# A change to a kernel

A Trainium2 kernel in raw Bass. Each change is traced through the code before it is run; then its result is given, and at the end why.

## The inputs

The reference program's inputs, by name, type and shape:

~~~text
x: float32 [4, 512, 128]
ctx_1024: float32 [4, 32, 128]
L0_attn_gate_w: float32 [128, 1, 7]
L0_attn_gate_b: float32 [128]
L0_attn_cand_w: float32 [128, 1, 7]
L0_attn_cand_b: float32 [128]
L0_attn_log_decay: float32 [128]
L0_attn_out_w: float32 [128, 128]
L0_attn_out_b: float32 [128]
L0_attn_norm_w: float32 [128]
L0_xattn_ln1_g: float32 [128]
L0_xattn_ln1_b: float32 [128]
L0_xattn_ln2_g: float32 [128]
L0_xattn_ln2_b: float32 [128]
L0_xattn_Wq: float32 [128, 1024]
L0_xattn_Wkv: float32 [128, 2048]
L0_xattn_Wo: float32 [1024, 128]
L0_ffn_Wq: float32 [128, 128]
L0_ffn_bq: float32 [128]
L0_ffn_Wk: float32 [128, 128]
L0_ffn_bk: float32 [128]
L0_ffn_Wv: float32 [128, 128]
L0_ffn_bv: float32 [128]
L0_ffn_Wo: float32 [128, 128]
L0_ffn_bo: float32 [128]
L0_ffn_router_w: float32 [128, 1]
L0_ffn_router_b: float32 [1]
L0_ffn_W1: float32 [4, 128, 512]
L0_ffn_b1: float32 [4, 512]
L0_ffn_W2: float32 [4, 512, 128]
L0_ffn_b2: float32 [4, 128]
L0_ffn_ln1_g: float32 [128]
L0_ffn_ln1_b: float32 [128]
L0_ffn_ln2_g: float32 [128]
L0_ffn_ln2_b: float32 [128]
L1_attn_norm1_w: float32 [128]
L1_attn_norm2_w: float32 [128]
L1_attn_conv_w: float32 [128, 4]
L1_attn_conv_b: float32 [128]
L1_attn_wq: float32 [128, 128]
L1_attn_wk: float32 [128, 128]
L1_attn_wv: float32 [128, 128]
L1_attn_wb: float32 [128, 16]
L1_attn_wa: float32 [128, 16]
L1_attn_wo: float32 [128, 128]
L1_attn_wg: float32 [128, 345]
L1_attn_wu: float32 [128, 345]
L1_attn_wd: float32 [345, 128]
L1_xattn_Wq: float32 [128, 128]
L1_xattn_bq: float32 [128]
L1_xattn_Wk: float32 [128, 128]
L1_xattn_bk: float32 [128]
L1_xattn_Wv: float32 [128, 128]
L1_xattn_bv: float32 [128]
L1_xattn_Wo: float32 [128, 128]
L1_xattn_bo: float32 [128]
L1_ffn_ln1_w: float32 [128]
L1_ffn_ln2_w: float32 [128]
L1_ffn_wqkv: float32 [192, 128]
L1_ffn_wo: float32 [128, 128]
L1_ffn_gate_w: float32 [8, 128]
L1_ffn_w13: float32 [8, 512, 128]
L1_ffn_w2: float32 [8, 128, 256]
~~~

## The kernel

This version passes the check below. Parts that the changes do not touch are left out, as marked.

~~~python
from contextlib import ExitStack
import numpy as np
import concourse.bass as bass
from concourse import mybir
ALU = mybir.AluOpType
ACT = mybir.ActivationFunctionType
AX = mybir.AxisListType
F32 = mybir.dt.float32
I32 = mybir.dt.int32
BF16 = mybir.dt.bfloat16
B, T, D = 4, 512, 128
H, HD = 16, 8
XH, XD = 16, 64
S = 32
# ... lines 15 to 18 left out
E1, C1 = 8, 2
FI, FC = 345, 3
FW = FI // FC
TAPS, CTAPS = 7, 4
PV_AT = 7
BL = 4
# ... lines 25 to 31 stand in the diff
QK_AT = (1, 3)
VEC = {}
for _n, _w in (("gate_w", 7), ("cand_w", 7), ("gate_b", 1), ("cand_b", 1), ("log_decay", 1), ("out_b", 1),
               ("norm_w", 1), ("x_ln1_g", 1), ("x_ln1_b", 1), ("x_ln2_g", 1), ("x_ln2_b", 1), ("f_bq", 1),
               ("f_bk", 1), ("f_bo", 1), ("router_b", 1), ("f_b1", 16), ("f_b2", 4), ("f_ln1_g", 1),
               ("f_ln1_b", 1), ("f_ln2_g", 1), ("f_ln2_b", 1), ("norm1_w", 1), ("norm2_w", 1), ("conv_w", 4),
               ("conv_b", 1), ("c_bq", 1), ("c_bk", 1), ("c_bv", 1), ("c_bo", 1), ("m_ln1_w", 1), ("m_ln2_w", 1),
               ("eps_attn", 1), ("eps5", 1), ("eps6", 1), ("four", 1), ("head_mask", 16), ("tie_rank", 32)):
    VEC[_n] = (sum(w for _, w in VEC.values()), _w)
NVEC = sum(w for _, w in VEC.values())
GROUPS = {
    "wA": (("out_w", 128), ("ident", 128), ("ones", 128)),
    "wB": (("Wq", 1024), ("Wkv", 2048), ("Wo", 1024)),
# ... lines 45 to 51 stand in the diff
           ("cos", 512), ("sin", 512), ("causal", 128), ("sel", 1024)),
    "wM1": (("w13", 4096), ("w2", 2048)),
}
def program(nc, xT, ctxT, vecs, groups, out, stages=6):
    ctx = ExitStack()
    with ctx:
# ... lines 58 to 60 left out
        def sem(name):
            if name not in sem_of:
                sem_of[name] = ctx.enter_context(nc.semaphore(name))
            return sem_of[name]
        vec = sb("vec", NVEC)
        x_cur = sb("x_cur", B * T).rearrange("p (b t) -> p b t", b=B)
        x_aux = sb("x_aux", B * T).rearrange("p (b t) -> p b t", b=B)
        cent = sb("cent", B * T).rearrange("p (b t) -> p b t", b=B)
        dev = sb("dev", B * T).rearrange("p (b t) -> p b t", b=B)
# ... lines 70 to 72 left out
        width = {g: sum(w for _, w in cols) for g, cols in GROUPS.items()}
        reg1 = sb("reg1", max(width["wB"], width["wD"]))
        reg2 = sb("reg2", max(width["wM0"], width["wM1"]))
# ... lines 76 to 78 left out
        wt = {}
# ... lines 80 to 87 left out
        ps = ctx.enter_context(nc.psum_tensor("ps", [128, 8, 512], F32))
# ... lines 89 to 100 left out
        class Norm:
            count = 0
# ... lines 103 to 111 left out
            def pe(self, e):
                def mean(n):
                    src, _, w, slot = self.chunks[n]
                    e.wait_ge(*self.ready[n])
                    if self.first >= 1:
                        e.wait_ge(sem("norm_done"), self.first)
                    e.matmul(ps[:, slot, 0:w], ones, src, start=True, stop=True).then_inc(sem("norm_mean"), 1)
                def var(n):
                    src, _, w, slot = self.chunks[n]
                    if not self.mean and self.first >= 1:
                        e.wait_ge(sem("norm_done"), self.first)
                    e.wait_ge(sem("norm_sq"), self.first + n + 1)
# ... lines 124 to 131 left out
            def act(self, e):
                if self.other_table:
                    e.preload_act_table_set("natural_log_exp_and_others")
                for n, (src, _, w, slot) in enumerate(self.chunks):
                    e.wait_ge(sem("norm_var"), self.first + n + 1)
                    e.activation(self.tmp(dev, n), ps[:, 4 + slot, 0:w], ACT.Ln,
                                 bias=v(self.eps)).then_inc(sem("norm_ln"), 1)
                    e.wait_ge(sem("norm_ln"), self.first + n + 1)
                    e.activation(self.tmp(dev, n), self.tmp(dev, n), ACT.Exp, scale=-0.5).then_inc(sem("norm_dev"), 1)
# ... lines 141 to 143 left out
            def dve_squares(self, e):
                for n, (src, dst, w, slot) in enumerate(self.chunks):
                    c = src
                    if self.mean:
                        c = self.tmp(cent, n)
                        e.wait_ge(sem("norm_mean"), self.first_mean + n + 1)
                        e.tensor_tensor(c, src, ps[:, slot, 0:w], ALU.subtract).then_inc(sem("norm_cent"), 1)
# ... lines 151 to 153 left out
                    if self.first:
                        e.wait_ge(sem("norm_done"), self.first)
                    e.tensor_tensor(self.tmp(dev, n), c, c, ALU.mult).then_inc(sem("norm_sq"), 1)
            def dve_scale(self, e):
                for n, (src, dst, w, slot) in enumerate(self.chunks):
                    c = self.tmp(cent, n) if self.mean else src
                    e.wait_ge(sem("norm_dev"), self.first + n + 1)
                    if self.gain is None:
                        e.tensor_tensor(dst, c, self.tmp(dev, n), ALU.mult).then_inc(sem("norm_done"), 1)
# ... lines 163 to 165 left out
                    else:
# ... lines 167 to 170 left out
                        e.tensor_scalar(dst, self.tmp(cent, n), v(self.bias), None,
                                        ALU.add).then_inc(sem("norm_done"), 1)
            def done(self, n):
                return sem("norm_done"), self.first + n + 1
        mean_count, scaled_count = [0], [0]
        def make_norm(*a, **k):
            n = Norm(*a, **k)
            n.first_mean, n.scaled = mean_count[0], scaled_count[0]
            if n.mean:
                mean_count[0] += len(n.chunks)
            if n.bias is not None:
                scaled_count[0] += len(n.chunks)
            return n
        def batches(src, dst):
            return [(src[:, b, :], dst[:, b, :], T, b) for b in range(B)]
        def counted(name, base=0, step=1):
            return [(sem(name), base + step * (b + 1)) for b in range(B)]
# ... lines 188 to 198 left out
        def load_first(e):
            for g in ("wB", "wC", "wM0", "wE", "wF"):
                e.dma_start(place[g][:, 0:width[g]], groups[g]).then_inc(sem("load_" + g), 16)
        P = TAPS // 2
# ... lines 203 to 211 left out
        def load_x(e):
# ... lines 213 to 215 left out
            e.dma_start(x_cur[:, :, :], xT).then_inc(sem("load_x"), 16)
            e.dma_start(ctx_in[:, :], ctxT).then_inc(sem("load_ctx"), 16)
        sp_steps += [load_x, load_first]
        n_ctx = make_norm([(ctx_in[:, :], ctx_ln[:, :], B * S, 3)], [(sem("load_ctx"), 16)], gain="x_ln1_g",
                          bias="x_ln1_b", other_table=True)
        def b1_dve(e):
# ... lines 222 to 226 left out
            for n, (acc, w, b0) in enumerate(((cand, "cand_w", 0), (gate, "gate_w", PB))):
                for k in range(TAPS):
# ... lines 229 to 231 left out
                    else:
                        e.wait_ge(sem(f"tap{n}"), k)
                        e.scalar_tensor_tensor(out=acc[:, b0:, :], in0=src, scalar=v(w, k), in1=acc[:, b0:, :],
                                               op0=ALU.mult, op1=ALU.add).then_inc(sem(f"tap{n}"), 1)
            n_ctx.dve_squares(e)
            e.wait_ge(sem("load_x"), 16)
            for b in range(B):
# ... lines 239 to 241 left out
                e.tensor_tensor_scan(hid[:, b, :], decay.to_broadcast([128, T]), gate[:, b, :], 0.0, ALU.mult,
                                     ALU.add).then_inc(sem("b1_scan"), 1)
            for b in range(B):
                e.wait_ge(sem("b1_proj"), b + 1)
                e.scalar_tensor_tensor(out=y1[:, b, :], in0=ps[:, b, :], scalar=v("out_b"), in1=x_cur[:, b, :],
                                       op0=ALU.add, op1=ALU.add).then_inc(sem("b1_y"), 1)
# ... lines 248 to 267 left out
        def b1_pe(e):
# ... lines 269 to 279 left out
            for b in range(B):
# ... lines 281 to 283 left out
                e.matmul(ps[:, b, :], wt["out_w"], hid[:, b, :], start=True, stop=True).then_inc(sem("b1_proj"), 1)
# ... lines 285 to 290 left out
        def residual(name, k, prev):
            def f(e):
                for b in range(B):
                    e.wait_ge(*prev.done(b))
                    e.tensor_tensor(x_aux[:, b, :], x_aux[:, b, :], x_cur[:, b, :], ALU.add).then_inc(sem(name), 1)
# ... lines 296 to 300 left out
        if stages >= 2:
# ... lines 302 to 480 left out
            def b2_act(e):
                def v_copy(b, j, bank, count):
                    k, a = divmod(j, 2)
                    e.wait_ge(sem("v_proj"), count + 1)
# ... lines 485 to 487 left out
                def exp(P, r):
# ... lines 489 to 491 left out
                    at_ = 2 * P % 4 + r
                    e.activation(prob_of(P, r).rearrange("p (a k) -> p a k", a=2), score_banks(r), ACT.Exp,
                                 bias=x_neg[:, at_:at_ + 1], accum_out=x_sums[:, at_:at_ + 1]).then_inc(sem("exp_done"), 1)
# ... lines 495 to 521 left out
            def b2_dve(e):
# ... lines 523 to 530 left out
                def normalise(P):
                    at_ = 2 * P % 4
# ... lines 533 to 582 left out
            def b2_pool(e):
                e.wait_ge(*b1_done)
                for n in range(XP):
# ... lines 586 to 589 left out
                    for r in range(2):
                        at_ = T * (1 - r)
# ... lines 592 to 598 left out
            n = make_norm(batches(x_aux, x_cur), [(sem("bank7_read"), at7["out", b]) for b in range(B)])
            add_norm(n)
            final = n
        def narrow(nth, src, src_ready, dst, tag, load, wq, wk, wv, wo, bias_v=None, rope=None):
# ... lines 603 to 656 left out
            def pe(e):
                e.wait_ge(sem("load_" + load), 16)
                mats = [wt[w] for w in ([wq, rope[0], wk, rope[1]] if rope else [wq, wk])]
                def qk(b, j):
                    if b:
                        e.wait_ge(*src_ready[b])
                        e.wait_ge(b7_read, at7["qk", b, j] - 1)
# ... lines 664 to 667 left out
                def pv(n_):
# ... lines 669 to 676 left out
                    for j in range(4):
                        i = e.matmul(ps[32 * j:32 * j + 32, 5, q0:T], vv[:, b % 2, p, G % 4 * 4 + j, :],
                                     p_t[:, n_ % 2 * 4 + j, q0:T], start=(p == 0), stop=(p == 3),
                                     skip_group_check=True)
                    i.then_inc(part_done, 1)
                def out(b):
                    e.wait_ge(ot_done, batches_0 + b + 1)
                    e.wait_ge(b7_read, at7["out", b, 0] - 1)
                    e.matmul(ps[:, 7, :], wt[wo], ot, start=True, stop=True).then_inc(written, 1)
                for j in range(NQ):
                    qk(0, j)
                for step in range(STEPS):
                    G, u = step // 16, step % 16
                    if G < NG:
# ... lines 691 to 696 left out
                        i = e.matmul(ps[:, step % S1, 0:keys(u)], q_pack[pack][0:ROWS, h, q * 128:q * 128 + 128],
                                     k_pack[pack][0:ROWS, h, 0:keys(u)], start=True, stop=not causal,
                                     skip_group_check=True)
# ... lines 700 to 704 left out
                    if 0 <= m < 16 * NG:
# ... lines 706 to 715 left out
                        i = e.matmul(ps[:, S1 + m % S2, q0:T], k_pack[pack][0:ROWS + 3, h, k * 128:k * 128 + 128],
                                     q_pack[pack][0:ROWS + 3, h, q0:T], start=True, stop=not causal,
                                     skip_group_check=True)
# ... lines 719 to 747 left out
            def act(e):
# ... lines 749 to 751 left out
                for step in range(STEPS):
                    G, u = step // 16, step % 16
                    if u == 7 and 1 <= G <= NG:
# ... lines 755 to 757 left out
                        e.copy(m_sb[:, (G - 1) % 2, :], ps[0:12, 6, :]).then_inc(m_copied, 1)
# ... lines 759 to 771 left out
            def split(e, b, which):
                for step in range(4):
                    for w in which:
                        s_, base = (split_q, split_k)[w], 4 * b
# ... lines 776 to 781 left out
                        else:
                            e.wait_ge(s_, base + step)
# ... lines 784 to 789 left out
                        i.then_inc(s_, 1)
            def dve(e):
                def qk(b, j):
                    e.wait_ge(written, at7["qk", b, j])
# ... lines 794 to 796 left out
                    bank = ps[:, 7 if b else 4 + j, :]
                    if rope:
# ... lines 799 to 801 left out
                        if j % 2:
                            e.wait_ge(b7_read, at7["qk", b, j])
                            e.tensor_tensor(dev[:, j - 1, :], dev[:, j - 1, :], dev[:, j, :],
                                            ALU.add).then_inc(qk_ready, 1)
                    else:
# ... lines 807 to 811 left out
                        e.wait_ge(b7_read, at7["qk", b, j])
# ... lines 813 to 829 left out
                for step in range(STEPS):
# ... lines 831 to 838 left out
                    if 0 <= g < NG:
# ... lines 840 to 845 left out
                        if r == 1:
# ... lines 847 to 849 left out
                            e.reciprocal(rs, turned[:, g % 2, :, HD]).then_inc(rs_done, 1)
# ... lines 851 to 856 left out
                    if G % 4 == 1 and G // 4 < B and u == 0:
# ... lines 858 to 864 left out
                        if bias_v:
                            bias = wt[bias_v].rearrange("p (h d) -> p h d", h=H).unsqueeze(1).to_broadcast(
                                [128, 4, H, HD])
                            e.tensor_tensor(out_v, in_v, bias, ALU.add).then_inc(b7_read, 1)
# ... lines 869 to 872 left out
            def pool(e):
# ... lines 874 to 878 left out
                e.memset(vv[:, :, :, :, HD:HD + 1].rearrange("p a k h n -> p (a k h) n"), 1.0).then_inc(vv_set, 1)
                def split_max(G):
                    base = 4 * G
# ... lines 882 to 886 left out
                    e.wait_ge(m_split, base + 1)
                    e.tensor_tensor(m_rest, m_t, pad[:, 0], ALU.subtract).then_inc(m_split, 1)
                    e.wait_ge(m_split, base + 2)
                    e.tensor_copy(pad[:, 1], m_rest).then_inc(m_split, 1)
                    e.wait_ge(m_split, base + 3)
                    e.tensor_tensor(pad[:, 2], m_rest, pad[:, 1], ALU.subtract).then_inc(m_split, 1)
                def combine(g):
# ... lines 894 to 896 left out
                    e.tensor_tensor(comb[:, :, 8 * (g % 4):8 * (g % 4) + 8], turned[:, g % 2, :, 0:HD],
                                    rs.unsqueeze(2).to_broadcast([128, 16, HD]), ALU.mult).then_inc(comb_done, 1)
# ... lines 899 to 911 left out
            def sp(e):
                for b in range(B):
# ... lines 914 to 927 left out
                    if b == 0:
                        e.wait_ge(ones_set, nth + 1)
                        for a in range(2):
                            e.dma_start(k_pack[a][ROWS:ROWS + 3, :, :],
                                        ones_row.unsqueeze(1).to_broadcast([3, H, T])).then_inc(ones_rows, 16)
# ... lines 933 to 938 left out
        if stages >= 3:
# ... lines 940 to 993 left out
            def moe_dve(e):
# ... lines 995 to 1022 left out
                for b in range(B):
                    if b + 1 < B:
                        masks(b + 1)
                    if b == 0:
                        e.wait_ge(sem("load_wF"), 16)
                        link(e, e.tensor_copy(wt_bf[:, 128:256], wt["causal"]))
                    total(b)
            def moe_sp(e):
# ... lines 1031 to 1038 stand in the diff
            pe_steps.append(moe_pe)
            act_steps.append(moe_act)
            pool_steps.append(moe_pool)
            dve_steps.append(moe_dve)
            sp_steps.append(moe_sp)
            n = make_norm(batches(x_aux, x_aux), counted("b3_sum"), gain="f_ln2_g", bias="f_ln2_b")
# ... lines 1045 to 1049 left out
        def gated(tag, per, rows, src, src_done, w_gate, w_up, w_down, act_r, weight=None, load=None, weight_ready=None,
                  extra=None):
            s_up, s_silu, s_prod, s_down = (sem(f"{tag}_{x}") for x in ("up", "silu", "prod", "down"))
# ... lines 1053 to 1110 left out
                        e.tensor_tensor(act_r[:, n % 4, :], act_r[:, n % 4, :], weight(b, i),
                                        ALU.mult).then_inc(s_in, 1)
            pe_steps.append(pe)
            act_steps.append(act)
            dve_steps.append(dve)
            if weight:
# ... lines 1117 to 1150 stand in the diff
            n = make_norm([(x_cur[:, b, :], xp[:, b, PADW:], T, b) for b in range(B)],
# ... lines 1152 to 1160 stand in the diff
            def split_i(x):
                return x.rearrange("p (i b n) -> p i b n", i=BL, b=B)
            def tokens_by_i(x):
                return x.rearrange("p b (n i) -> p i b n", i=BL)
            def b4_pe(e):
                e.wait_ge(sem("load_wD"), 16)
                e.wait_ge(sem("b4_xc"), 1)
                def proj(w, bank, b):
                    e.matmul(ps[:, bank, :], wt[w], x_aux[:, b, :], start=True, stop=True).then_inc(sem("b4_proj"), 1)
# ... lines 1170 to 1188 left out
                for b in range(B):
                    e.wait_ge(sem("b4_square"), B + b + 1)
                    e.matmul(ps[:, 4 + b, :], wt["head_one"], q_sq[:, b * T:b * T + T], start=True,
                             stop=True).then_inc(sem("b4_sum"), 1)
                e.wait_ge(sem("b4_dve_read"), 2)
# ... lines 1194 to 1200 stand in the diff
                    if g >= 2:
                        e.wait_ge(sem("b4_picked"), g - 1)
                    for b in range(B):
                        rhs = source(b)
                        cols_ = rhs.shape[1] if len(rhs.shape) == 2 else rhs.shape[1] * rhs.shape[2]
                        i = e.matmul(ps[32 * b:32 * b + 32, 6 + g % 2, 0:cols_], matrix, rhs, start=True, stop=True)
                    i.then_inc(sem("b4_pick"), 1)
                def whole(x):
                    return lambda b: split_i(x)[:, :, b, :]
                pick_k = [wt["pick_k"][:, d * 32:d * 32 + 32] for d in range(HD)]
                pick_v = [wt["pick_v"][:, j * 32:j * 32 + 32] for j in range(4)]
                e.wait_ge(sem("b4_ready"), READY["ke"])
                pick(GAMMA, pick_k[0], lambda b: split_i(g_gamma)[:, BL - 1, b, :])
                for d in range(HD):
                    pick(KE + d, pick_k[d], whole(g_ke))
                e.wait_ge(sem("b4_ready"), READY["w"])
                for d in range(HD):
                    pick(WW + d, pick_k[d], whole(g_w))
# ... lines 1219 to 1230 stand in the diff
                e.wait_ge(sem("b4_proj"), B)
                e.activation(split_i(g_alpha), tokens_by_i(ps[:, 0:B, :]), ACT.Sigmoid,
                             bias=v("four")).then_inc(sem("b4_act_read"), 1)
                e.wait_ge(sem("b4_proj"), 2 * B)
                e.activation(split_i(g_beta), tokens_by_i(ps[:, B:2 * B, :]), ACT.Sigmoid).then_inc(sem("b4_act_read"), 1)
                e.preload_act_table_set("natural_log_exp_and_others")
                for n_, (sq, r, first) in enumerate(((k_sq, r_k, 2 * B), (q_sq, r_q, 4 * B))):
                    for b in range(B):
                        e.wait_ge(sem("b4_proj"), first + b + 1)
                        e.activation(sq[:, b * T:b * T + T], ps[:, b, :], ACT.Square).then_inc(sem("b4_square"), 1)
                    for b in range(B):
# ... lines 1242 to 1245 left out
                        e.activation(x, x, ACT.Exp, scale=-0.5).then_inc(sem("b4_rlen"), 1)
                def picked(g):
                    bank = ps[:, 6 + g % 2, :]
                    full = bank.rearrange("p (i n) -> p i n", i=BL)
                    e.wait_ge(sem("b4_pick"), g + 1)
                    if g == GAMMA:
                        i = e.copy(gamma, bank[:, 0:NB])
                    elif g < WW:
                        i = e.copy(k_end[:, :, g - KE].rearrange("p (n i) -> p i n", i=BL), full)
# ... lines 1255 to 1269 stand in the diff
                        e.activation(rank1[:, n_ % 2, js, :, BL], hist[:, n_, js, :], ACT.Copy,
                                     scale=gamma[:, n_:n_ + 1]).then_inc(carry[a], 1)
                    if n_ < PICKS - QK:
                        picked(QK + n_)
            def b4_dve(e):
# ... lines 1275 to 1290 left out
                for i in range(1, BL):
                    o = e.tensor_tensor(g_[:, i, :], g_[:, i - 1, :], a_[:, i, :], ALU.mult)
                    if i == BL - 1:
                        o.then_inc(sem("b4_ready"), 1)
# ... lines 1295 to 1306 left out
                e.scalar_tensor_tensor(out=split_i(g_u), in0=tokens_by_i(ps[:, B:2 * B, :]), scalar=-1.0,
                                       in1=split_i(g_beta), op0=ALU.mult, op1=ALU.mult).then_inc(sem("b4_dve_read"), 1)
                e.wait_ge(sem("b4_ready"), READY["gamma"])
                link(e, e.tensor_tensor(g_w, g_z, g_gamma, ALU.mult))
                for s_ in range(1, BL):
                    if s_ > 1:
# ... lines 1313 to 1319 stand in the diff
                                tokens_by_i(r_q.rearrange("p (b t) -> p b t", b=B)), ALU.mult).then_inc(sem("b4_dve_read"), 1)
                e.tensor_tensor(g_ke, g_k, g_to_end, ALU.mult).then_inc(sem("b4_ready"), 1)
                e.wait_ge(sem("b4_dve_read"), 2)
                e.tensor_tensor(g_gq, g_q, g_gamma, ALU.mult).then_inc(sem("b4_ready"), 1)
                e.wait_ge(sem("b4_prod"), BL - 1)
                for x in (g_w, g_u):
# ... lines 1326 to 1332 stand in the diff
                            if i == s_ == BL - 1:
                                o.then_inc(sem("b4_ready"), 1)
                                e.wait_ge(sem("b4_ready"), READY["w" if x is g_w else "u"])
                            else:
                                link(e, o)
                for s_ in range(BL):
                    w = (BL - s_) * M
# ... lines 1340 to 1347 stand in the diff
                e.wait_ge(sem("b4_solved"), 1)
                e.wait_ge(sem("b4_picked"), QK)
                k4, y4 = (x.rearrange("p (n i) d -> p n i d", i=BL) for x in (k_end, y))
                for n_ in range(NB):
                    ch = n_ // CB
                    if n_ % CB == 0:
                        e.wait_ge(sem("b4_vset"), ch + 1)
                    if n_ == 2 * CB:
                        e.wait_ge(sem("b4_picked"), PICKS)
                    slot = n_ % (2 * CB)
                    for a, js in enumerate(halves):
                        if n_:
                            e.wait_ge(state[a], n_)
                        e.tensor_tensor(terms[:, slot, :, js, 0:HD],
                                        y4[:, n_, :, 0:HD].unsqueeze(2).to_broadcast([128, BL, 2, HD]),
                                        hist[:, n_, js, :].unsqueeze(1).to_broadcast([128, BL, 2, HD]),
                                        ALU.mult).then_inc(scan[a], 1)
                    for a, js in enumerate(halves):
# ... lines 1366 to 1414 stand in the diff
                        e.wait_ge(scan[a], 3 * CB * (ch - 1))
                    for i in range(BL):
                        o = e.tensor_copy(terms[:, ch % 2 * CB:(ch % 2 + 1) * CB, i, :, HD],
                                          y[:, ch * CB * BL + i:(ch + 1) * CB * BL:BL, HD:12])
                    o.then_inc(sem("b4_vset"), 1)
                e.wait_ge(sem("b4_solved"), 1)
# ... lines 1421 to 1447 stand in the diff
            pool_steps.append(b4_pool)
# ... lines 1449 to 1455 stand in the diff
                link(e, e.tensor_tensor(x_aux[:, b, :], ps[:, 4 + b % 2, :], x_aux[:, b, :], ALU.add))
                return e.tensor_tensor(x_aux[:, b, :], x_aux[:, b, :], x_cur[:, b, :], ALU.add)
            gated("b4f", FC, FW, hn, [n.done(b) for b in range(B)],
                  lambda i: wt["wg"][:, i * FW:(i + 1) * FW], lambda i: wt["wu"][:, i * FW:(i + 1) * FW],
                  lambda i: wt["wd"][0:FW, i * 128:(i + 1) * 128], act4, extra={"total": b4_total})
# ... lines 1461 to 1463 left out
        if stages >= 5:
# ... lines 1465 to 1471 left out
            oc = c(2 * T).rearrange("p (a t) -> p a t", a=2)
# ... lines 1473 to 1475 left out
            def b5_pe(e):
# ... lines 1477 to 1479 left out
                e.matmul(ps[:, 4, 0:B * S], wt["c_Wk"], ctx_in[:, :], start=True, stop=True).then_inc(sem("b5_proj"), 1)
# ... lines 1481 to 1485 left out
                for b in range(B):
                    e.matmul(ps[:, b, :], wt["c_Wq"], x_cur[:, b, :], start=True, stop=True).then_inc(sem("b5_proj"), 1)
# ... lines 1488 to 1539 left out
            def b5_dve(e):
# ... lines 1541 to 1551 left out
                def heads(b):
# ... lines 1553 to 1555 left out
                    e.tensor_scalar(oc[:, b % 2, :], ps[:, 4 + b % 2, :], v("c_bv"), None,
                                    ALU.add).then_inc(sem("b5_heads"), 1)
                def total(b):
                    e.wait_ge(sem("b5_out"), b + 1)
                    e.scalar_tensor_tensor(out=x_aux[:, b, :], in0=ps[:, 6 + b % 2, :], scalar=v("c_bo"),
                                           in1=x_cur[:, b, :], op0=ALU.add, op1=ALU.add).then_inc(sem("b5_sum"), 1)
                hs = lambda x: x.unsqueeze(2).to_broadcast([128, H, S])
                for n_ in range(N5 + 8):
                    if n_ < N5:
# ... lines 1565 to 1570 left out
                        e.tensor_tensor(pc[:, a, :, :], score, hs(st5[:, 0, a, :]),
                                        ALU.subtract).then_inc(sem("b5_shift"), 1)
# ... lines 1573 to 1595 left out
        if stages >= 6:
# ... lines 1597 to 1636 left out
            def r_wide(e, b, ex):
# ... lines 1638 to 1641 left out
                e.copy(wide_w[:, b % 2, ex, :], ps[:, 6 + ex % 2, :]).then_inc(sem("r_wide"), 1)
            def top2_a(e, b):
# ... lines 1644 to 1648 left out
                e.tensor_tensor(pr, lg, bc(r1[0]), ALU.subtract).then_inc(sem("r_shift"), 1)
# ... lines 1650 to 1728 left out
            def w13_of(i, half):
                ex, k = i // C1, i % C1
                at_ = ex * 512 + half * 256 + k * 128
# ... lines 1732 to 1740 left out
        def store(e):
            for b in range(B):
                e.wait_ge(*final.done(b))
                e.dma_start(out[:, b, :], x_cur[:, b, :]).then_inc(sem("stored"), 16)
# ... lines 1745 to 1775 left out
def layouts(i):
    f = np.float32
    one = lambda a: np.asarray(a).reshape(-1, 1)
    vec = {
# ... lines 1780 to 1797 left out
        "tie_rank": np.tile(np.arange(E1, 0, -1).astype(f), (128, 4)),
# ... lines 1799 to 1801 left out
    tr = np.transpose
# ... lines 1803 to 1808 left out
    ang = np.arange(T, dtype=f)[:, None] * inv[None, :]
    cos, sin = np.cos(ang).astype(f), np.sin(ang).astype(f)
    cosT = np.tile(np.concatenate([cos, cos], 1).T, (16, 1))
    sinT = np.tile(np.concatenate([-sin, sin], 1).T, (16, 1))
    row_h, row_d = np.arange(128)[:, None] // HD, np.arange(128)[:, None] % HD
# ... lines 1814 to 1822 stand in the diff
          == np.arange(128)[None, None, :] // 8).astype(f).reshape(128, 512)
    causal = np.where(np.arange(128)[None, :] > np.arange(128)[:, None], f(NEG), f(0))
    sel = np.zeros((128, 8, 128), f)
    for ex in range(8):
        sel[ex:24:8, ex] = 1.0
    mats = {
# ... lines 1829 to 1831 left out
        "f_Wq": by_dim(i["L0_ffn_Wq"], 1), "f_Wk": by_dim(i["L0_ffn_Wk"], 1), "f_Wv": i["L0_ffn_Wv"],
        "f_bv": np.repeat(i["L0_ffn_bv"].reshape(1, 128), 128, 0),
        "f_Wo": group_rows(i["L0_ffn_Wo"]), "router": np.repeat(i["L0_ffn_router_w"], 128, 1),
        "W1": tr(i["L0_ffn_W1"], (1, 0, 2)).reshape(128, 2048),
        "W2": tr(i["L0_ffn_W2"].reshape(16, 128, 128), (1, 0, 2)).reshape(128, 2048),
# ... lines 1837 to 1844 stand in the diff
        "m_kr": by_dim(tr(swap(mk)), 1), "m_v": tr(mv), "m_wo": group_rows(tr(i["L1_ffn_wo"])), "m_gate": tr(i["L1_ffn_gate_w"]),
        "cos": by_dim(cosT, 0), "sin": by_dim(sinT, 0), "causal": causal, "sel": sel.reshape(128, 1024),
        "w13": tr(i["L1_ffn_w13"], (2, 0, 1)).reshape(128, 4096),
        "w2": tr(i["L1_ffn_w2"].reshape(8, 128, 2, 128), (3, 0, 2, 1)).reshape(128, 2048),
    }
# ... lines 1850 to 1866 left out
~~~

## The check

Each version is built for the chip and then run in the instruction-level simulator with its race detector on. The run must end, and the outputs must be finite and agree with the reference within bounds. A version can fail by a data race, a semaphore race, a deadlock, NaN or inf, wrong values, a read of memory that it has not written, or a refusal by the build. The simulator fills memory that was never written with NaN and refuses most reads of bytes that still belong to an earlier tile.

## Change 1, to the kernel above

~~~diff
--- before.py
+++ after.py
@@ -25,7 +25,9 @@
 NB = T // BL
 CB = 16
 NCB = NB // CB
-OUT_OPS = 4 + 2 * BL
+OUT = ((0, 32), (32, 32), (64, 32), (96, 16), (112, 16))
+OUT_OPS = 2 * 4 + BL
+OUT_LAG = 8
 NEG = -1.0e30
 TURN_AT = 3
 PV_PARTS = ((), (), (), (), (), (0,), (1, 2), (3, 4))
@@ -45,7 +47,7 @@
     "wC": (("f_Wq", 128), ("f_Wk", 128), ("f_Wv", 128), ("f_bv", 128), ("f_Wo", 128), ("router", 128)),
     "wM0": (("W1", 2048), ("W2", 2048)),
     "wD": (("g_wq", 128), ("g_wk", 128), ("g_wv", 128), ("g_wb", 128), ("g_wa", 128), ("pick_k", 256), ("pick_v", 128),
-           ("head_one", 128), ("head_pick", 32), ("o_s", 2048), ("wg", FI),
+           ("head_one", 128), ("spread", 512), ("to_wide", 256), ("o_wide", 512), ("o_own", 128), ("wg", FI),
            ("wu", FI), ("wd", 384)),
     "wE": (("c_Wq", 128), ("c_Wk", 128), ("c_Wv", 128), ("c_Wo", 128), ("v_mask", 512)),
     "wF": (("m_q", 128), ("m_qr", 128), ("m_k", 128), ("m_kr", 128), ("m_v", 128), ("m_wo", 128), ("m_gate", 8),
@@ -1031,8 +1033,7 @@
                 e.wait_ge(sem("b2_out"), B)
                 e.dma_start(reg1[:, 0:width["wD"]], groups["wD"]).then_inc(sem("load_wD"), 16)
                 if stages >= 4:
-                    e.wait_ge(sem("b4_out"), OUT_OPS * (NCB - 1))
-                    e.wait_ge(sem("b4_last_out"), OUT_OPS)
+                    e.wait_ge(sem("b4_mixed"), len(OUT))
                 else:
                     e.wait_ge(sem("moe_down"), B * NI)
                 e.dma_start(reg2[:, 0:width["wM1"]], groups["wM1"]).then_inc(sem("load_wM1"), 16)
@@ -1117,34 +1118,37 @@
                 pool_steps.append(pool)
         if stages >= 4:
             c = Carve()
-            o_all = cent.rearrange("p b t -> p (b t)")
             y_flat = c(T * 12)
-            k_end_flat, q_raw_flat = c(T * HD), c(T * HD)
-            hist_flat = c((NB + 1) * 32)
+            k_end_flat = c(T * HD)
+            hist_flat = c(NB * 32)
             terms_flat = c(2 * CB * 144)
-            rank1 = c(2 * 32 * (BL + 1)).rearrange("p (a j d l) -> p a j d l", a=2, j=4, l=BL + 1)
-            gamma = c(NB)
+            slack = reg1[:, width["wD"]:width["wD"] + 64 * (BL + 1) + NB]
+            rank1 = slack[:, 0:64 * (BL + 1)].rearrange("p (a j d l) -> p a j d l", a=2, j=4, l=BL + 1)
+            gamma = slack[:, 64 * (BL + 1):]
             g_k, g_q = c(B * T), c(B * T)
             y = y_flat.rearrange("p (t w) -> p t w", w=12)
-            k_end, q_raw = (x.rearrange("p (t d) -> p t d", d=HD) for x in (k_end_flat, q_raw_flat))
+            k_end = k_end_flat.rearrange("p (t d) -> p t d", d=HD)
             hist = hist_flat.rearrange("p (n j d) -> p n j d", j=4, d=HD)
             terms = terms_flat.rearrange("p (c n i j d) -> p (c n) i j d", c=2, n=CB, i=BL, j=4)
             xp = y_flat[:, 0:B * (T + CTAPS - 1)].rearrange("p (b t) -> p b t", b=B)
-            xa_flat = x_aux.rearrange("p b t -> p (b t)")
-            qk_dot = xa_flat.rearrange("p (s n i) -> p s n i", s=BL, i=BL)
             M = B * NB
+            flat = lambda x: x.rearrange("p b t -> p (b t)")
             g_alpha, g_beta = hist_flat[:, 0:BL * M], hist_flat[:, BL * M:2 * BL * M]
             g_z, g_tmp = terms_flat[:, 0:BL * M], terms_flat[:, BL * M:BL * M + M]
             g_pk, k_sq = y_flat[:, 0:6 * M], y_flat[:, 6 * M:10 * M]
-            r_k, r_q = q_raw_flat[:, 0:B * T], q_raw_flat[:, B * T:2 * B * T]
             q_sq, g_to_end = k_end_flat[:, 0:B * T], k_end_flat[:, B * T:2 * B * T]
+            qk = c(10 * M)
+            r_k, r_q = g_q, qk[:, 0:B * T]
             g_w, g_u, g_ke = (reg2[:, a * B * T:(a + 1) * B * T] for a in range(3))
-            g_gamma, g_gq = o_all, dev.rearrange("p b t -> p (b t)")
-            g_pq = (xa_flat, o_all[:, 0:3 * M], hist_flat[:, BL * M:BL * M + 2 * M], o_all[:, 3 * M:4 * M])
-            OC = CB * BL * 32
-            prod_o = [reg2[:, a * OC:(a + 1) * OC] for a in range(2)]
-            neg_delta = reg2[:, T * HD:T * (HD + 4)].rearrange("p (n i j) -> p n i j", i=BL, j=4)
-            o_tok = o_all.rearrange("p (t j) -> p t j", j=4)
+            g_gamma, g_gq = flat(cent), flat(dev)
+            PAIR0 = (0, 4, 7, 9)
+            g_pq = (flat(x_aux), hist_flat[:, 4 * M:7 * M], reg2[:, 8 * M:10 * M], hist_flat[:, 7 * M:8 * M])
+            def qk_of(s_):
+                return qk[:, PAIR0[s_] * M:(PAIR0[s_] + BL - s_) * M].rearrange("p (i b n) -> p b n i", i=BL - s_, b=B)
+            q_wide = [x.rearrange("p b (n i) -> p b n i", i=BL) for x in (x_aux, cent)]
+            neg_delta = g_k.rearrange("p (n i j) -> p n i j", i=BL, j=4)
+            o_prod = reg2[:, 0:8 * M].rearrange("p (a b t) -> p a b t", a=8, b=B)
+            o_own = reg2[:, 8 * M:12 * M].rearrange("p (s b n i) -> p s b n i", s=BL, b=B, i=BL)
             PADW = CTAPS - 1
             halves = (slice(0, 2), slice(2, 4))
             scan, state, carry = ([sem(f"b4_{x}{a}") for a in range(2)] for x in ("scan", "state", "carry"))
@@ -1152,9 +1156,9 @@
                           [final.done(b) for b in range(B)], gain="norm1_w", eps="eps6", mean=False)
             add_norm(n)
             n4 = n
-            PAIR0 = (None, 0, 3, 5)
-            GAMMA, KE, WW, UU, QK, GQ = 0, 1, 9, 17, 21, 25
-            PICKS = 33
+            PK0 = (None, 0, 3, 5)
+            GAMMA, KE, WW, UU, QK, GQ = 0, 1, 9, 17, 21, 31
+            PICKS = 39
             READY = {x: n_ + 1 for n_, x in enumerate(("gamma", "ke", "gq", "w", "u", "q0", "q1", "q2", "q3"))}
             def by_i(x):
                 return x.rearrange("p (i m) -> p i m", i=BL)
@@ -1194,7 +1198,7 @@
                 e.wait_ge(sem("b4_ln"), 2 * B)
                 for s_ in range(1, BL):
                     e.wait_ge(sem("b4_prod"), s_)
-                    for x in range(PAIR0[s_], PAIR0[s_] + BL - s_):
+                    for x in range(PK0[s_], PK0[s_] + BL - s_):
                         e.matmul(ps[:, x, :], wt["head_one"], g_pk[:, x * M:x * M + M], start=True,
                                  stop=True).then_inc(sem("b4_dot"), 1)
                 def pick(g, matrix, source):
@@ -1219,12 +1223,17 @@
                 e.wait_ge(sem("b4_ready"), READY["u"])
                 for j in range(4):
                     pick(UU + j, pick_v[j], whole(g_u))
+                def wide(g, matrix, rhs):
+                    e.wait_ge(sem("b4_picked"), g - 1)
+                    e.matmul(ps[:, 6 + g % 2, :], matrix, rhs, start=True, stop=True).then_inc(sem("b4_pick"), 1)
                 for s_ in range(BL):
                     e.wait_ge(sem("b4_ready"), READY[f"q{s_}"])
-                    view = g_pq[s_].rearrange("p (i b n) -> p i b n", i=BL - s_, b=B)
-                    pick(QK + s_, wt["head_pick"], lambda b: view[:, :, b, :])
-                for d in range(HD):
-                    pick(GQ + d, pick_k[d], whole(g_gq))
+                    for i in range(BL - s_):
+                        wide(QK + PAIR0[s_] + i, wt["head_one"], g_pq[s_][:, i * M:i * M + M])
+                for a in range(2):
+                    for b in range(B):
+                        wide(GQ + a * B + b, wt["to_wide"][:, a * 128:a * 128 + 128],
+                             split_i(g_gq)[:, :, b, :].rearrange("p i n -> p n i"))
             def b4_act(e):
                 e.wait_ge(sem("b4_conv"), CTAPS)
                 e.activation(x_aux[:, :, :], x_aux[:, :, :], ACT.Silu, bias=v("conv_b")).then_inc(sem("b4_xc"), 1)
@@ -1255,15 +1264,15 @@
                     elif g < QK:
                         i = e.copy(y[:, :, g - WW].rearrange("p (n i) -> p i n", i=BL), full)
                     elif g < GQ:
-                        s_ = g - QK
-                        i = e.copy(qk_dot[:, s_, :, s_:].rearrange("p n i -> p i n"), full[:, 0:BL - s_, :])
+                        i = e.activation(qk[:, (g - QK) * M:(g - QK) * M + M], bank, ACT.Copy, scale=-1.0)
                     else:
-                        i = e.copy(q_raw[:, :, g - GQ].rearrange("p (n i) -> p i n", i=BL), full)
+                        a, b = divmod(g - GQ, B)
+                        i = e.copy((x_aux, cent)[a][:, b, :], bank)
                     i.then_inc(sem("b4_picked"), 1)
                 for g in range(QK):
                     picked(g)
                 e.wait_ge(sem("b4_solved"), 1)
-                for n_ in range(NB):
+                for n_ in range(NB - 1):
                     for a, js in enumerate(halves):
                         if n_:
                             e.wait_ge(state[a], n_)
@@ -1313,7 +1322,7 @@
                         e.wait_ge(sem("b4_prod"), s_ - 1)
                     link(e, e.tensor_tensor(z_[:, s_:, :], z_[:, s_:, :], a_[:, 1:BL + 1 - s_, :], ALU.mult))
                     w = (BL - s_) * M
-                    e.tensor_tensor(g_pk[:, PAIR0[s_] * M:PAIR0[s_] * M + w], g_z[:, s_ * M:], g_k[:, 0:w],
+                    e.tensor_tensor(g_pk[:, PK0[s_] * M:PK0[s_] * M + w], g_z[:, s_ * M:], g_k[:, 0:w],
                                     ALU.mult).then_inc(sem("b4_prod"), 1)
                 e.wait_ge(sem("b4_rlen"), 2 * B)
                 e.tensor_tensor(split_i(g_q), tokens_by_i(ps[:, 0:B, :]),
@@ -1326,7 +1335,7 @@
                     x_ = by_i(x)
                     for i in range(1, BL):
                         for s_ in range(1, i + 1):
-                            pair = PAIR0[s_] + i - s_
+                            pair = PK0[s_] + i - s_
                             e.wait_ge(sem("b4_dot"), pair + 1)
                             link(e, e.tensor_tensor(g_tmp, ps[:, pair, :], x_[:, i - s_, :], ALU.mult))
                             o = e.tensor_tensor(x_[:, i, :], x_[:, i, :], g_tmp, ALU.subtract)
@@ -1340,8 +1349,8 @@
                     if s_:
                         q_ = by_i(g_q)[:, s_:, :]
                         link(e, e.tensor_tensor(q_, q_, a_[:, 1:BL + 1 - s_, :], ALU.mult))
-                    if s_ in (1, 3):
-                        e.wait_ge(sem("b4_picked"), GAMMA + 1)
+                    if s_ == 2:
+                        e.wait_ge(sem("b4_picked"), WW)
                     e.tensor_tensor(g_pq[s_], g_q[:, s_ * M:], g_k[:, 0:w], ALU.mult).then_inc(sem("b4_ready"), 1)
                     e.wait_ge(sem("b4_ready"), READY[f"q{s_}"])
                 e.memset(hist[:, 0, :, :], 0.0).then_inc(sem("b4_solved"), 1)
@@ -1366,49 +1375,55 @@
                         e.wait_ge(scan[a], 3 * n_ + 1)
                         e.tensor_reduce(neg_delta[:, n_, :, js], terms[:, slot, :, js, :], AX.X,
                                         ALU.add).then_inc(scan[a], 1)
-                    for a, js in enumerate(halves):
-                        e.wait_ge(scan[a], 3 * n_ + 2)
-                        e.tensor_tensor(rank1[:, n_ % 2, js, :, 0:BL],
-                                        neg_delta[:, n_, :, js].rearrange("p l j -> p j l").unsqueeze(2).to_broadcast(
-                                            [128, 2, HD, BL]),
-                                        k4[:, n_, :, :].rearrange("p l d -> p d l").unsqueeze(1).to_broadcast(
-                                            [128, 2, HD, BL]), ALU.mult).then_inc(scan[a], 1)
-                    for a, js in enumerate(halves):
-                        e.wait_ge(scan[a], 3 * n_ + 3)
-                        e.wait_ge(carry[a], n_ + 1)
-                        e.tensor_reduce(hist[:, n_ + 1, js, :], rank1[:, n_ % 2, js, :, :], AX.X,
-                                        ALU.add).then_inc(state[a], 1)
-                e.wait_ge(sem("b4_out"), OUT_OPS * (NCB - 2))
-                outputs(e, NCB - 1, sem("b4_last_out"), 0)
-                for b in range(B):
-                    e.wait_ge(sem("b4_mix"), b + 1)
-                    e.tensor_tensor(x_aux[:, b, :], ps[:, b, :], x_cur[:, b, :], ALU.add).then_inc(sem("b4_h"), 1)
-            def outputs(e, ch, s_, base):
-                count = [base]
-                def then(i):
-                    count[0] += 1
-                    i.then_inc(s_, 1)
-                    e.wait_ge(s_, count[0])
-                q4 = q_raw.rearrange("p (n i) d -> p n i d", i=BL)
-                blks = slice(ch * CB, (ch + 1) * CB)
-                prod = prod_o[ch % 2].rearrange("p (n i j d) -> p n i j d", n=CB, i=BL, j=4)
-                for i in range(BL):
-                    o = e.tensor_tensor(prod[:, :, i, :, :],
-                                        q4[:, blks, i, :].unsqueeze(2).to_broadcast([128, CB, 4, HD]),
-                                        hist[:, blks, :, :], ALU.mult)
-                then(o)
-                flat = prod_o[ch % 2].rearrange("p (x d) -> p x d", d=HD)
-                then(e.tensor_tensor(flat[:, :, 0:4], flat[:, :, 0:4], flat[:, :, 4:8], ALU.add))
-                then(e.tensor_tensor(flat[:, :, 0:2], flat[:, :, 0:2], flat[:, :, 2:4], ALU.add))
-                out_ = o_all[:, ch * CB * BL * 4:(ch + 1) * CB * BL * 4]
-                then(e.tensor_tensor(out_, flat[:, :, 0], flat[:, :, 1], ALU.add))
-                o4 = out_.rearrange("p (n i j) -> p n i j", i=BL, j=4)
-                own = prod_o[ch % 2][:, 0:CB * BL * 4].rearrange("p (n i j) -> p n i j", i=BL, j=4)
-                for s2 in range(BL):
-                    then(e.tensor_tensor(own[:, :, s2:, :], neg_delta[:, blks, :BL - s2, :],
-                                         qk_dot[:, s2, blks, s2:].unsqueeze(3).to_broadcast([128, CB, BL - s2, 4]),
-                                         ALU.mult))
-                    then(e.tensor_tensor(o4[:, :, s2:, :], o4[:, :, s2:, :], own[:, :, s2:, :], ALU.subtract))
+                    if n_ < NB - 1:
+                        for a, js in enumerate(halves):
+                            e.wait_ge(scan[a], 3 * n_ + 2)
+                            e.tensor_tensor(rank1[:, n_ % 2, js, :, 0:BL],
+                                            neg_delta[:, n_, :, js].rearrange("p l j -> p j l").unsqueeze(2).to_broadcast(
+                                                [128, 2, HD, BL]),
+                                            k4[:, n_, :, :].rearrange("p l d -> p d l").unsqueeze(1).to_broadcast(
+                                                [128, 2, HD, BL]), ALU.mult).then_inc(scan[a], 1)
+                        for a, js in enumerate(halves):
+                            e.wait_ge(scan[a], 3 * n_ + 3)
+                            e.wait_ge(carry[a], n_ + 1)
+                            e.tensor_reduce(hist[:, n_ + 1, js, :], rank1[:, n_ % 2, js, :, :], AX.X,
+                                            ALU.add).then_inc(state[a], 1)
+                    for oc, step in out_steps.get(n_, ()):
+                        output(e, oc, step)
+                for oc, step in out_steps["tail"]:
+                    output(e, oc, step)
+            out_steps = {}
+            for oc, (n0, size) in enumerate(OUT):
+                at_ = n0 + size + (OUT_LAG if size == 32 else 4)
+                for step in range(OUT_OPS + 1):
+                    where = at_ + step + (6 if step == OUT_OPS else 0)
+                    out_steps.setdefault(where if where < NB else "tail", []).append((oc, step))
+            def out_bank(oc):
+                return ps[:, 4 + oc % 4, :].rearrange("p (b t) -> p b t", b=B)
+            def output(e, oc, step):
+                n0, size = OUT[oc]
+                blks, t0, t1 = slice(n0, n0 + size), n0 * BL, (n0 + size) * BL
+                if step == OUT_OPS:
+                    e.wait_ge(sem("b4_mixed"), oc + 1)
+                    e.tensor_tensor(x_aux[:, :, t0:t1], out_bank(oc)[:, :, 0:size * BL], x_cur[:, :, t0:t1],
+                                    ALU.add).then_inc(sem("b4_h"), 1)
+                    return
+                if step == 0 and oc:
+                    e.wait_ge(sem("b4_mixed"), oc)
+                if step < 8:
+                    a, j = divmod(step, 4)
+                    e.wait_ge(sem("b4_spread"), 3 * oc + a + 1)
+                    state_ = ps[:, 0:B, a * 128:a * 128 + size * BL].rearrange("p b (n j) -> p b n j", j=4)[:, :, :, j]
+                    o = e.tensor_tensor(o_prod[:, step, :, 0:size * BL].rearrange("p b (n i) -> p b n i", i=BL),
+                                        q_wide[a][:, :, blks, :],
+                                        state_.unsqueeze(3).to_broadcast([128, B, size, BL]), ALU.mult)
+                else:
+                    s_ = step - 8
+                    e.wait_ge(sem("b4_spread"), 3 * oc + 3)
+                    delta = ps[:, 0:B, 256:256 + size * BL].rearrange("p b (n i) -> p b n i", i=BL)
+                    o = e.tensor_tensor(o_own[:, s_, :, 0:size, s_:], qk_of(s_)[:, :, blks, :],
+                                        delta[:, :, :, 0:BL - s_], ALU.mult)
+                o.then_inc(sem("b4_oprod"), 1)
             def b4_pool(e):
                 def vset(ch):
                     for a in range(2 if ch >= 2 else 0):
@@ -1421,27 +1436,46 @@
                 e.wait_ge(sem("b4_picked"), QK)
                 vset(0)
                 vset(1)
-                e.wait_ge(sem("b4_picked"), PICKS)
-                for ch in range(NCB - 1):
+                e.wait_ge(sem("b4_picked"), GQ)
+                e.memset(reg2[:, 8 * M:12 * M], 0.0)
+                for ch in range(2, NCB):
                     for a in range(2):
-                        e.wait_ge(scan[a], 3 * CB * ch + 3 * CB)
-                    if ch + 2 < NCB:
-                        vset(ch + 2)
-                    outputs(e, ch, sem("b4_out"), OUT_OPS * ch)
+                        e.wait_ge(scan[a], 3 * CB * (ch - 1))
+                    vset(ch)
             def b4_pe2(e):
-                e.wait_ge(sem("b4_ready"), READY["u"])
-                for ch in range(NCB):
-                    if ch < NCB - 1:
-                        e.wait_ge(sem("b4_out"), OUT_OPS * (ch + 1))
-                    else:
-                        e.wait_ge(sem("b4_last_out"), OUT_OPS)
-                    cols_ = slice(ch * CB * BL, (ch + 1) * CB * BL)
+                def spread(out_, j, rhs_of, first):
                     for b in range(B):
+                        rows = slice(32 * b, 32 * b + 32)
+                        i = e.matmul(out_(b), wt["spread"][rows, j * 128:j * 128 + 128], rhs_of(rows), start=(j == 0),
+                                     stop=(j == 3), skip_group_check=True)
+                    if j == 3:
+                        i.then_inc(sem("b4_spread"), 1)
+                for oc, (n0, size) in enumerate(OUT):
+                    blks, cols_ = slice(n0, n0 + size), size * BL
+                    for a in range(2):
+                        e.wait_ge(state[a], n0 + size - 1)
+                    if oc:
+                        e.wait_ge(sem("b4_oprod"), OUT_OPS * oc)
+                    for a in range(2):
                         for j in range(4):
-                            i = e.matmul(ps[:, b, cols_], wt["o_s"][:, (b * 4 + j) * 128:(b * 4 + j + 1) * 128],
-                                         o_tok[:, cols_, j], start=(j == 0), stop=(j == 3))
-                        if ch == NCB - 1:
-                            i.then_inc(sem("b4_mix"), 1)
+                            spread(lambda b: ps[:, b, a * 128:a * 128 + cols_], j,
+                                   lambda rows: hist[rows, blks, :, 4 * a + j], a)
+                    for a in range(2):
+                        e.wait_ge(scan[a], 3 * (n0 + size) - 1)
+                    for j in range(4):
+                        spread(lambda b: ps[:, b, 256:256 + cols_], j, lambda rows: neg_delta[rows, blks, :, j], 2)
+                    if oc >= 4:
+                        e.wait_ge(sem("b4_h"), oc - 3)
+                    for step in range(OUT_OPS):
+                        e.wait_ge(sem("b4_oprod"), OUT_OPS * oc + step + 1)
+                        if step < 8:
+                            lhs, rhs = wt["o_wide"][:, step % 4 * 128:step % 4 * 128 + 128], o_prod[:, step, :, 0:cols_]
+                        else:
+                            lhs = wt["o_own"]
+                            rhs = o_own[:, step - 8, :, 0:size, :].rearrange("p b n i -> p b (n i)")
+                        i = e.matmul(out_bank(oc)[:, :, 0:cols_], lhs, rhs, start=(step == 0),
+                                     stop=(step == OUT_OPS - 1), skip_group_check=True)
+                    i.then_inc(sem("b4_mixed"), 1)
             pe_steps += [b4_pe, b4_pe2]
             act_steps.append(b4_act)
             dve_steps.append(b4_dve)
@@ -1449,7 +1483,7 @@
             c = Carve()
             hn = c(B * T).rearrange("p (b t) -> p b t", b=B)
             act4 = c(4 * T).rearrange("p (s t) -> p s t", s=4)
-            n = make_norm([(x_aux[:, b, :], hn[:, b, :], T, b) for b in range(B)], counted("b4_h"), gain="norm2_w",
+            n = make_norm([(x_aux[:, b, :], hn[:, b, :], T, b) for b in range(B)], [(sem("b4_h"), len(OUT))] * B, gain="norm2_w",
                           eps="eps6", mean=False)
             add_norm(n)
             def b4_total(e, b):
@@ -1814,9 +1848,13 @@
     col_h, col_half = np.arange(32)[None, :] // 2, np.arange(32)[None, :] % 2
     pick_k = np.concatenate([(row_h == col_h) & (row_d == d) for d in range(HD)], 1).astype(f)
     pick_v = np.concatenate([(row_h == col_h) & (row_d == 4 * col_half + j) for j in range(4)], 1).astype(f)
-    o_s = np.zeros((4, 16, 2, 4, 4, 128), f)
-    for b in range(4):
-        o_s[b, :, :, b] = i["L1_attn_wo"].reshape(16, 2, 4, 128)
+    quarter = np.arange(128)[None, :]
+    row_hh = np.arange(128)[:, None] % 32
+    spread = np.concatenate([row_hh == quarter // 4] * 4, 1) & np.concatenate(
+        [quarter % 4 == j for j in range(4)], 1)
+    to_wide = np.concatenate([(row_h == quarter // 8) & (row_d == 4 * a + quarter % 4) for a in range(2)], 1).astype(f)
+    w_out = i["L1_attn_wo"].reshape(16, 2, 4, 128)
+    o_wide = tr(np.repeat(w_out[:, :, None], 4, 2), (0, 1, 2, 3, 4)).reshape(128, 512)
     wd = np.zeros((128, 3, 128), f)
     wd[:FW] = tr(i["L1_attn_wd"].reshape(3, FW, 128), (1, 0, 2))
     vm = (np.arange(128)[:, None, None] // 32 + 4 * np.arange(4)[None, :, None]
@@ -1837,8 +1875,7 @@
         "g_wq": i["L1_attn_wq"], "g_wk": i["L1_attn_wk"], "g_wv": i["L1_attn_wv"],
         "g_wb": np.repeat(i["L1_attn_wb"], HD, 1), "g_wa": np.repeat(i["L1_attn_wa"], HD, 1),
         "pick_k": pick_k, "pick_v": pick_v, "head_one": (row_h == row_h.T).astype(f),
-        "head_pick": (row_h == col_h).astype(f),
-        "o_s": o_s.reshape(128, 2048), "wg": i["L1_attn_wg"], "wu": i["L1_attn_wu"], "wd": wd.reshape(128, 384),
+        "spread": spread.astype(f), "to_wide": to_wide, "o_wide": o_wide, "o_own": i["L1_attn_wo"], "wg": i["L1_attn_wg"], "wu": i["L1_attn_wu"], "wd": wd.reshape(128, 384),
         "c_Wq": tr(i["L1_xattn_Wq"]), "c_Wk": tr(i["L1_xattn_Wk"]), "c_Wv": tr(i["L1_xattn_Wv"]),
         "c_Wo": tr(i["L1_xattn_Wo"]), "v_mask": vm,
         "m_q": by_dim(tr(qkv[:128]), 1), "m_qr": by_dim(tr(swap(qkv[:128])), 1), "m_k": by_dim(tr(mk), 1),
~~~

### Trace

1. Hunks in order. Constants: `OUT` (5 chunks), `OUT_OPS = 12`, `OUT_LAG = 8`. `wD`: `head_pick`, `o_s` out; `spread`, `to_wide`, `o_wide`, `o_own` in. `moe_sp`: waits `b4_mixed` instead of `b4_out`/`b4_last_out`. Carve: `rank1`, `gamma` move to `reg1` slack, `neg_delta` to `g_k`, `r_k` to `g_q`, new `qk`, `hist` loses one block, `g_pq`, `o_prod`, `o_own` placed anew. Pair tables: `PAIR0`, `PK0`, `PICKS = 39`. `b4_pe`: `wide` picks in banks 6 and 7. `b4_act`: negated `qk`, GQ copies into `x_aux`/`cent`, loop to `NB - 1`. `b4_dve`: `PK0`, one moved wait, guarded last trip, interleaved `output`. `b4_pool`: memset, `vset` only. `b4_pe2`: `spread` into banks 0 to 3, mix into banks 4 to 7. Norm readiness: `b4_h` 5. Layouts: new matrices.

2. Sizes. NB = 128, M = 512, B*T = 4M. New wD = 640 + 256 + 128 + 128 + 512 + 256 + 512 + 128 + 1074 = 3634; wB = 4096, so `reg1` is 4096 wide. Slack needs 320 + 128 = 448 and ends at column 4082, inside. `reg2` is 6144 = 12M; `o_prod` 0:8M and `o_own` 8M:12M fill it exactly. `hist` is 4096 = 8M. The carve total rises from 27616 to 28160 floats; its capacity is in left-out lines, so that stays open.

3. Do old bytes survive under new names? The slack holds the tail of `Wo`; the wD load waits `b2_out` B, and b4 work waits `load_wD`. `g_ke` is `reg2` 8M:12M, the same bytes as `g_pq[2]` at 8M:10M. The wait `sem("b4_picked"), WW` (9) at `s_ == 2` covers picks 0 to 8, so the KE reads are over. `g_pq[1]` and `g_pq[3]` lie in `hist` 4M:8M (blocks 64 up), over `g_beta`, whose last printed use is in `g_u` on the same engine. The scan reaches block 64 only after the `PICKS` wait at n_ = 32. `neg_delta` over `g_k` follows every printed read of `g_k` on VectorE. The r_k read is in left-out lines.

4. Is `o_own` zeroed before use? The memset waits `b4_picked` GQ = 31, which is every QK pick, so `g_pq[2]` is dead. It carries no increment, but the same Q7 cores then run `vset(2)`, whose last copy increments `b4_vset`. VectorE waits for 3 at n_ = 32, and the first `o_own` write is step 8 of chunk 0 at n_ = 48. Each core handles its own partitions in order, so the later completion covers the memset.

5. Counts. `scan[a]` gains 3 per trip except the last: 3*127 + 2 = 383 at the end. PE asks 3*(112+16) - 1 = 383. For chunk 0, 3*32 - 1 = 95 = 3*31 + 2, the reduce of trip 31. `state[a]` ends at 127 and the last request is 127. `carry` needs 127, and ACT loops 127 trips. Picks: ACT makes 21, then 18 more inside the loop, to 39. No wait exceeds its supply. `vset(2)` asks `scan` 48, met after trip 15, so VectorE can reach n_ = 32.

6. Values. `spread` sends row 32b + 2h + half to partition 8h + 4half + j. State columns are (n, value j), with partition quarter giving key dim 4a + jj; `to_wide` gives q at the same dim; `o_wide` repeats the weight over jj for each value j. Delta lands at value dim 4half + j, and `o_own` is the plain weight. `scale=-1.0` on qk times the negative delta matches the old subtraction. `qk_of(s_)` index i is token s + i, and the write goes to `s_:`. The arithmetic closes.

7. Operand legality and row tiles. Each `spread` matmul uses K = 32 rows at 32b and writes bank b only, so two row tiles never share a bank. Columns are at most 128 per region, 384 in all. Each mix matmul writes at most 4*128 = 512 columns, one bank. The VectorE ops have one PSUM input each. `start=(j == 0)` for a = 1 clears only bits, after a = 0 has finished, so its data remain.

8. Buffers between chunks. `o_prod` step 0 waits `b4_mixed` oc, so PE has read the former products. Chunk 4 reuses bank 4 after `b4_h` 1. The mix writes only its own tokens of `x_aux`, after its wait for `b4_mixed` oc + 1, which follows the q reads of those tokens. `load_wM1` after `b4_mixed` 5 follows every `reg2` reader.

9. Banks 0 to 3: is a VectorE read kept away from a TensorE write? PE issues for each chunk the a = 0 group, the a = 1 group, then the delta group, all into `ps[:, b, ...]`, with increments 3oc+1, 3oc+2, 3oc+3. VectorE steps 0 to 3 wait only `sem("b4_spread"), 3 * oc + a + 1`, with a = 0, and read `ps[:, 0:B, a * 128:...]`. Nothing orders that read against the a = 1 and delta writes to the same banks and all partitions. PE does not wait for `b4_oprod` of this chunk between the groups. The Trainium skill's PSUM page says TensorE writes and VectorE reads on one bank and quadrant at once collide even at disjoint columns, so the different columns give no protection.

10. Does it occur in time? For chunk 0, VectorE reads at n_ = 40 while the writes became ready about n_ = 31, so a gap of time separates them, though not a semaphore. Chunk 4 has none: 132 >= NB puts all its steps in `"tail"`. Its PE groups wait `b4_oprod` 48, reached at chunk 3's step 11 on n_ = 127. The tail is (3,12), (4,0), (4,1) and on. After 16 matmuls PE posts `b4_spread` 13, and 32 more into banks 0 to 3 follow at once. VectorE has only one short mix, bank 7, before (4,0). It is released by 13 just as the a = 1 writes start, so the overlap is likely in fact.

11. Remaining: picks alternate banks 6 and 7 under `e.wait_ge(sem("b4_picked"), g - 1)`. The norm after it waits `b4_h` 5, so its bank writes in 4 to 7 come after the mix reads.

12. Weighing: counts, shapes, values and buffer reuse close. The one unclosed place is VectorE reading banks 0 to 3 after only the first or the second of three write groups. It is unordered for every chunk and close in time for the last. The forecast is a PSUM bank conflict reported as a data race; the doubt is whether the detector counts disjoint columns of one bank. The unseen carve capacity is a lesser risk.

Verdict before the run: it fails with a data race (chance of passing: 42 in 100).

### Result

The version failed with a data race.

~~~text
PsumBankConflict: PSUM bank conflict (core 0): DVE READ(ps) and the earlier PE WRITE(ps) both use PSUM bank 0, partitions 0-31, and nothing orders them: the earlier instruction is PE instruction #3392 and engine DVE is only synchronized with PE instructions through #3363.
Prior Instruction I-6014 :  PE Matmult out=[dt.float32@ps_set+256:[[4096, 128], [1, 128]]] in=[dt.float32@arena_set+18947:[[28288, 32], [4, 128]], dt.float32@reg1_set+1536:[[4096, 32], [1, 128]]] start_tensor_calc=False stop_tensor_calc=True tile_size=(32, 128) tile_position=(0, 0) 
Current Instruction I-17728 : DVE TensorTensor wait:S[b4_spread]>=1 out=[dt.float32@reg2_set:[[6144, 128], [1, 512]]] in=[dt.float32@x_aux_set:[[2048, 128], [512, 4], [1, 128]], dt.float32@ps_set:[[4096, 128], [512, 4], [4, 32], [0, 4]]] op=AluOpType.mult  update:S[b4_oprod]++1
~~~

## Trying a fix

Step 9 of the trace found this fault. The message's DVE wait `S[b4_spread]>=1` is the `a = 0` wait of chunk 0, and PE #3392 writes bank 0 at column 256, the delta group, while DVE is synchronized only through #3363. The repair must make the first product wait for all three groups.

~~~diff
--- before.py
+++ after.py
@@ -1413,5 +1413,5 @@
                 if step < 8:
                     a, j = divmod(step, 4)
-                    e.wait_ge(sem("b4_spread"), 3 * oc + a + 1)
+                    e.wait_ge(sem("b4_spread"), 3 * oc + 3)
                     state_ = ps[:, 0:B, a * 128:a * 128 + size * BL].rearrange("p b (n j) -> p b n j", j=4)[:, :, :, j]
                     o = e.tensor_tensor(o_prod[:, step, :, 0:size * BL].rearrange("p b (n i) -> p b n i", i=BL),
~~~

Every read of banks 0 to 3 now follows the third increment of its chunk, and the next chunk's writes already wait for `OUT_OPS * oc` products. No deadlock is added: the delta group needs `scan` 95, 191, 287, 335 and 383, each reached before the chunk's step 0. The mix banks are ordered by `b4_mixed` and `b4_h`. What remains is a hidden fault after block 40, in the unsignalled memset, the values or left-out lines; that risk is moderate. Chance of passing: 82 in 100.

The patched version passed the check.

The run confirms that the one moved wait orders these reads and that no second fault was hidden behind it; the patched version was not run on a chip. The patch cures the fault. It gives up the overlap of the a = 0 and a = 1 products with the later `spread` groups of the same chunk, an overlap that the shared banks forbid. The printed code shows no other place to mend.

## Why change 1 failed

The deciding rule: a TensorE write and a VectorE read in one bank and quadrant must be ordered, disjoint columns included; the PSUM page in the Trainium skill gives the hazard behind it, the two accesses at once.

Before the change the output products read only SBUF, and the closing read of `ps[:, b, :]` waited `b4_mix`, posted after the last write to that bank.

A run on a chip can go wrong, since the chip does not arbitrate: it raises `PSUM_COLLISION` and reads can return wrong data. Chunk 0's accesses are probably far apart in time; chunk 4's likely overlap.

The trace in hindsight. Step 9 decided it, with the right cause and the right semaphore values. One slip there: steps 0 to 3 "wait only" `b4_spread`. Step 0 also waits `b4_mixed` when oc is nonzero, but that wait concerns the former chunk's mix, so the gap remains. Step 10 looked to chunk 4 for overlap, while the message names chunk 0, where absence of order sufficed. Step 12's doubt about disjoint columns is settled: they were flagged. The capacity left open in step 2 is settled too: the message's `arena_set` row of 28288 holds the 28160 counted. The counts of step 5 stand unchanged in the patched version, and the values of step 6 passed the comparison with the reference. Step 3 left the r_k read to omitted lines; the passing run reported no fault there.

To carry over. When several matmul groups share PSUM banks and a reader on another engine is released before the last group is written, check that every later write to the same bank and quadrant is ordered against the read; separate columns or a long gap in time give no order.
